# A change to a kernel

A Trainium2 kernel in raw Bass. Each change is traced through the code before it is run; then its result is given, and at the end why.

## The inputs

The reference program's inputs, by name, type and shape:

~~~text
L0_attn_x: float32 [2, 1024, 512]
L0_attn_wq: float32 [512, 4096]
L0_attn_wk: float32 [512, 1024]
L0_attn_wv: float32 [512, 1024]
L0_attn_wo: float32 [4096, 512]
L0_ffn_w12: float32 [1024, 512]
L0_ffn_b12: float32 [1024]
L0_ffn_w3: float32 [512, 512]
L0_ffn_b3: float32 [512]
L0_c: float32 [2, 512]
L0_wmod: float32 [512, 3072]
~~~

## The kernel

This version passes the check below. Parts that the changes do not touch are left out, as marked.

~~~python
from contextlib import ExitStack
import concourse.bass as bass
from concourse import mybir
P = 128
F32 = mybir.dt.float32
F32R = mybir.dt.float32r
U8 = mybir.dt.uint8
ALU = mybir.AluOpType
ACT = mybir.ActivationFunctionType
AX = mybir.AxisListType
EPS = 1e-5
MIN_GATE = 0.25
# ... lines 13 to 35 left out
def adaln_block(nc, x, wq, wk, wv, wo, w12, b12, w3, b3, cond, wmod, cos, sin, x1_spill, out):
    B, SEQ, D = x.shape
    DH = cos.shape[0]
    NKV = wk.shape[1] // DH
    G = wq.shape[1] // DH // NKV
    M = w3.shape[0]
    KT = D // P
    NT = SEQ // P
    CH = 4
    CT = CH * P
    SCALE = float(DH) ** -0.5
    assert (B, NT, KT, G, DH, M, D) == (2, 8, 4, 4, 128, 512, 512)
    STEPS = B * NKV
    with ExitStack() as ctx:
        def sb(name, shape, dt):
            return ctx.enter_context(nc.sbuf_tensor(name, shape, dt))
        def sem(name):
            return ctx.enter_context(nc.semaphore(name))
        base = {}
        def sbr(name, shape, dt):
            base[name] = nc.sbuf_base
            return sb(name, shape, dt)
        def over(name, region, offset, shape, dt):
# ... lines 59 to 65 stand in the diff
        tab = sbr("tab", [P, 2, SEQ], F32)
        bc = sbr("bc", [P, 3, B, D], F32)
        st = sb("st", [P, 5, 512], F32)
        rA = sb("rA", [P, 3, 512], F32)
# ... lines 70 to 72 left out
        pm = sbr("pm", [P, 2, 2, G, P], F32R)
        oT = sbr("oT", [P, 2, G, P], F32R)
        xin = sb("xin", [P, 2, D], F32)
        xh = sbr("xh", [P, 2, D], F32)
        ident = sb("ident", [P, P], F32)
        swapped = sb("swapped", [P, 2, 64], U8)
        modT = sb("modT", [P, 4, KT, B], F32)
# ... lines 80 to 82 left out
        half = sb("half", [P, 1], F32)
        stat = sb("stat", [P, 2, 6], F32)
        hstat = sb("hstat", [P, 6], F32)
        hmv = sb("hmv", [P, 4], F32)
        mv = sb("mv", [P, 2, 4], F32)
        mx = sb("mx", [P, 2, G], F32)
        nb = sb("nb", [P, 2, G], F32)
# ... lines 90 to 116 stand in the diff
             "u_plo", "u_mask", "u_av", "u_ohi", "u_olo", "u_op", "u_y"))
        j_pe, j_act, j_done = sem("j_pe"), sem("j_act"), sem("j_done")
        v_turn, v_half = sem("v_turn"), sem("v_half")
        r_cos, r_sin, r_sum, r_hi = sem("r_cos"), sem("r_sin"), sem("r_sum"), sem("r_hi")
        w_in = [sem(f"w_in{i}") for i in range(5)]
        w_hi, w_lo = sem("w_hi"), sem("w_lo")
        x_in = [sem(f"x_in{i}") for i in range(2)]
        l_stat, l_var, l_rstd, l_norm, l_hi = (sem(n) for n in ("l_stat", "l_var", "l_rstd", "l_norm", "l_hi"))
# ... lines 125 to 140 stand in the diff
            return bass.AP(pS, first, [[1024, P], [512 + step, 2], [256, 2], [1, width]])
        def blocks(q, part):
            return q[:, part].rearrange("p h q -> p (h q)").rearrange("p (t h q) -> p t h q", t=2 * CH, h=G)
        block = ctx.enter_context(nc.Block())
# ... lines 145 to 170 stand in the diff
            if t < 8:
                return x1b[:, t - 4, :]
            return y[:, t - 8, :]
        def ln_dst(L, part):
            if L < NT:
                return hT[:, part, :, L * P:(L + 1) * P]
            return qT[(L // 4) % 2][:, part, :, (L % 4) * P:(L % 4 + 1) * P]
# ... lines 178 to 183 left out
        def _(pe):
# ... lines 185 to 228 left out
            def bank_free(f, per, j, r=None):
                f.wait(j_act, per, j - 1)
                if r is None:
                    f.wait(j_done, per, j - 1)
                elif r:
                    f.wait(r_cos, PER_R, r)
# ... lines 235 to 244 left out
            def turn_v(f, j):
                f.wait(j_act, PER_J, j + 1)
                f.wait(j_done, PER_J, j - 5)
                for t in range(CH):
                    last = nc.tensor.transpose(pXx[:, t * P:(t + 1) * P], rB[:, j % 3, t * P:(t + 1) * P], ident[:])
# ... lines 250 to 262 stand in the diff
                bank_free(Frame(pe, 0), 0, j)
                pe.wait_ge(w_in[W % 5], 16 * (W // 5 + 1))
                for k in range(KT):
                    last = nc.tensor.transpose(pP[j % 2][:, k * P:(k + 1) * P], st[:, W % 5, k * P:(k + 1) * P],
# ... lines 267 to 281 left out
            def slot_late(f, u, b):
                js, second = u // NT, u % NT >= CH
                if u == 5:
# ... lines 285 to 290 stand in the diff
                scores(f, u, b)
                if prev2:
                    p_times_v(f, u - 2, b if u >= 2 else b - 1)
                if prev:
                    trans(f, u - 1)
                jobs()
                if prev2:
                    out_proj(f, u - 2)
                late()
            def weight_pair(u, i):
                if u < NT - 1:
# ... lines 302 to 375 stand in the diff
                        unit_step(f, u, b, lambda: slot_jobs(f, u, b), lambda: slot_late(f, u, b))
                f = Frame(pe, s0 + NKV - 1)
# ... lines 378 to 452 left out
        def _(act):
            def split_weight(f, dst, W, slot):
                f.wait(w_in[slot], 32, 16 * (W // 5 + 1))
                nc.scalar.copy(dst, st[:, slot, :]).then_inc(w_hi, 1)
# ... lines 457 to 472 left out
            def swap(f, j):
                f.wait(j_pe, PER_J, j + 1)
                f.wait(j_done, PER_J, j - 2)
                r = j % 3
                nc.scalar.copy(rB[0:64, r, :], pP[j % 2][64:128, :])
                nc.scalar.copy(rB[64:128, r, :], pP[j % 2][0:64, :]).then_inc(j_act, 1)
            def rope_hi(f, name, ch, j, r):
                f.wait(r_sum, PER_R, r)
                if name == "K":
                    dst, src = kv[:, 0, 0, ch * CT:(ch + 1) * CT], rA[:, j % 3, :]
                else:
                    dst = blocks(qT[ch], 0)[:, :, SLOT[name] - 1, :]
                    src = rA[:, j % 3, :].rearrange("p (t q) -> p t q", q=64)
                nc.scalar.copy(dst, src).then_inc(r_hi, 1)
# ... lines 487 to 490 left out
            def v_hi(f, ch, v):
                f.wait(v_turn, PER_V, v)
                nc.scalar.copy(kv[:, 0, 1, ch * CT:(ch + 1) * CT], pXx[:]).then_inc(v_half, 1)
            def jobs_act(f, u, b, js=0):
# ... lines 495 to 507 left out
                elif t % CH == 2:
                    hi("Q1"), sw("Q2"), sw("Q3")
                else:
# ... lines 511 to 529 stand in the diff
                dst = hT[:, 0, :, i * P:(i + 1) * P] if i < 8 else wp[:, 0, 0:4, (i - 8) * P:(i - 7) * P]
                last = nc.scalar.copy(dst, pP[j % 2][:].rearrange("p (k t) -> p k t", k=KT))
                last.then_inc(j_act, 1)
            def side_act(f, b):
                kind, of = (0, 1) if b == 0 else (2, 0)
# ... lines 535 to 547 left out
            def unit_step(f, u, b, jobs, prev=True, prev2=True, split=True):
# ... lines 549 to 557 left out
                if split and u in (3, 4, 5):
# ... lines 559 to 614 stand in the diff
                    f = Frame(act, s, regs, s0)
# ... lines 616 to 635 left out
            def ff_act(i):
# ... lines 637 to 641 left out
                nc.scalar.activation(pr[:, i % 2].rearrange("p h q -> p (h q)"), bank, ACT.Silu,
                                     bias=b12T[:, mp:mp + 1]).then_inc(f_silu, 1)
# ... lines 644 to 646 left out
                if c == 0 and mp == 0:
# ... lines 648 to 653 stand in the diff
                ff_act(i)
        @block.vector
        def _(dve):
# ... lines 657 to 684 left out
            def rope_cos(f, ch, j):
                f.wait(j_act, PER_J, j + 1)
                f.wait(j_done, PER_J, j - 2)
                nc.vector.tensor_tensor(rA[:, j % 3, :], pP[j % 2][:], tab[:, 0, ch * CT:(ch + 1) * CT],
                                        ALU.mult).then_inc(r_cos, 1)
            def rope_sum(f, j, r):
                f.wait(r_sin, PER_R, r)
                f.wait(r_cos, PER_R, r)
                nc.vector.tensor_tensor(rA[:, j % 3, :], rA[:, j % 3, :], rB[:, j % 3, :], ALU.add
                                        ).then_inc(r_sum, 1)
# ... lines 695 to 703 left out
            def v_lo(f, ch, v):
                f.wait(v_half, PER_V, v)
                nc.vector.tensor_tensor(kv[:, 1, 1, ch * CT:(ch + 1) * CT], pXx[:],
                                        kv[:, 0, 1, ch * CT:(ch + 1) * CT], ALU.subtract).then_inc(j_done, 1)
# ... lines 708 to 732 left out
            def late_dve(f, u, js=0):
                if u % CH == 3:
# ... lines 735 to 745 stand in the diff
                nc.vector.tensor_scalar(mv[:, L % 2, 2:3], mv[:, L % 2, 1:2], EPS, None, ALU.add
# ... lines 747 to 768 stand in the diff
                dst, hi = ((hT[:, a, :, i * P:(i + 1) * P] if i < 8 else wp[:, a, 0:4, (i - 8) * P:(i - 7) * P])
                           for a in (1, 0))
                nc.vector.tensor_tensor(dst, pP[j % 2][:].rearrange("p (k t) -> p k t", k=KT), hi, ALU.subtract
                                        ).then_inc(j_done, 1)
# ... lines 773 to 789 left out
            def split_weight(f, dst, W, slot):
                f.wait(w_hi, PER_W, W + 1)
                nc.vector.tensor_tensor(dst[1], st[:, slot, :], dst[0], ALU.subtract).then_inc(w_lo, 1)
# ... lines 793 to 821 left out
            nc.vector.tensor_tensor(csil[:].rearrange("p k b -> p b k"),
                                    pXx[:, 0:B * KT].rearrange("p (b k) -> p b k", b=B), cT[:, 1], ALU.mult
                                    ).then_inc(s_cdve, 1)
            for a in range(2):
                nc.vector.tensor_copy(swapped[0:64, a, :], rA[0:64, 2, P * a:P * a + 64])
# ... lines 827 to 849 stand in the diff
                                               op1=ALU.mult).then_inc(s_gdve, 1)
# ... lines 851 to 889 stand in the diff
                        unit_step(f, u, b, lambda mid: jobs_dve(f, u, b, mid, js=u // NT),
# ... lines 891 to 908 left out
            p_lo(fl, -1)
# ... lines 910 to 915 stand in the diff
                if i >= 3:
                    dve.wait_ge(f_hi, i - 2)
                    dve.wait_ge(f_lo, i - 2)
                bank = pS[:, 512:1024] if i % 2 == 0 else pAv[:]
# ... lines 920 to 928 left out
            def ff_gate(i):
                dve.wait_ge(f_out, i + 1)
# ... lines 931 to 937 stand in the diff
                if 3 <= i < 11:
# ... lines 939 to 949 left out
        def _(pool):
# ... lines 951 to 976 left out
            def ln_rstd(L):
                pool.wait_ge(l_var, L + 1)
                nc.gpsimd.tensor_tensor(mv[:, L % 2, 3:4], mv[:, L % 2, 2:3], half[:], ALU.pow).then_inc(l_rstd, 1)
# ... lines 980 to 982 left out
            def unit_step(f, u, b, jobs, prev=True):
                if prev:
                    mask(f, u - 1)
                normalise(f, u)
                jobs()
                if u == 4:
                    side_rstd(f)
# ... lines 990 to 996 stand in the diff
                nc.gpsimd.tensor_tensor(y[:, t, :], y[:, t, :], xin[:, xpos[("fin", NT * b + t)] % 2, :],
                                        ALU.add).then_inc(s_fin, 1)
            def spill(t):
                pool.wait_ge(s_fin, t + 1)
                pool.dma_start(x1_spill[t * P:(t + 1) * P, :], y[:, t, :]).then_inc(s_spill[t], 16)
            def clear_y(t):
                pool.wait_ge(s_spill[t], 16)
                pool.memset(y[:, t, :], 0.0).then_inc(s_zero, 1)
            def residual_bias(i):
                if i < NT:
# ... lines 1007 to 1017 stand in the diff
            nc.gpsimd.affine_select(out=rA[:, 2, 0:P], in_=rA[:, 2, 0:P], compare_op=ALU.is_ge, fill=0.0, base=0,
                                    pattern=[[-1, P]], channel_multiplier=1).then_inc(s_const, 1)
            nc.gpsimd.affine_select(out=rA[:, 2, P:2 * P], in_=rA[:, 2, P:2 * P], compare_op=ALU.is_gt, fill=0.0,
                                    base=0, pattern=[[1, P]], channel_multiplier=-1).then_inc(s_const, 1)
            pool.wait_ge(s_const, 5)
# ... lines 1023 to 1044 stand in the diff
                        clear_y(u + 4)
                if b == 1:
# ... lines 1047 to 1067 left out
            finish(fl, -1, 1)
            def ff_residual(i):
# ... lines 1070 to 1075 stand in the diff
                residual_bias(i)
                if i >= 4:
# ... lines 1078 to 1081 left out
        def _(sp):
            def load_piece(f, W, src):
                slot = W % 5
                f.wait(w_lo, PER_W, W - 4)
                f.stand()
                sp.dma_start(st[:, slot, :] if src.shape[-1] == 512 and len(src.shape) == 2 else
                             st[:, slot, :].rearrange("p (k n) -> p k n", k=KT), src).then_inc(w_in[slot], 16)
            def column_piece(w, col):
                return w.rearrange("(k p) n -> p k n", p=P)[:, :, bass.ds(col, DH)]
# ... lines 1091 to 1097 left out
                load_piece(f, W + 5, column_piece(wv, g * DH))
            def load_x(i):
# ... lines 1100 to 1132 stand in the diff
                if b == 1:
                    f.wait(s_zero, 1, 0)
                    f.stand()
                src = x[1, bass.ds(t * P, P), :] if b == 0 else x1_spill[bass.ds(t * P, P), :]
                sp.dma_start(hx[:], src).then_inc(h_in, 16)
# ... lines 1138 to 1146 left out
            for b in range(B):
# ... lines 1148 to 1153 left out
                    store_side(f, b, s - s0)
                f = Frame(sp, s0 + NKV - 1)
# ... lines 1156 to 1177 stand in the diff
                    sp.wait_ge(j_pe, FFN_JOB + i - 5 + 1)
                else:
                    sp.wait_ge(w_lo, W - 4)
# ... lines 1181 to 1186 left out
                    load_x(xpos[("fin", tile)])
                if i == 8:
                    sp.wait_ge(j_done, JB + PER_J * (STEPS - 1) + 5)
                    for t in range(4):
                        sp.wait_ge(s_spill[t], 16)
                    sp.dma_start(x1a[:], x1_spill[0:CT, :].rearrange("(t p) d -> p t d", p=P)
                                 ).then_inc(x1_in[0], 16)
# ... lines 1194 to 1201 stand in the diff
                sp.wait_ge(s_spill[t], 16)
            sp.wait_ge(u_av, PER_U * STEPS)
            sp.dma_start(x1b[:], x1_spill[CT:2 * CT, :].rearrange("(t p) d -> p t d", p=P)).then_inc(x1_in[1], 16)
# ... lines 1205 to 1221 left out
        args.append(nc.dram_tensor(name, a.shape, _mybir.dt.from_np(a.dtype), kind="ExternalInput").ap())
# ... lines 1223 to 1225 left out
    half = dh // 2
# ... lines 1227 to 1235 left out
~~~

## The check

Each version is built for the chip and then run in the instruction-level simulator with its race detector on. The run must end, and the outputs must be finite and agree with the reference within bounds. A version can fail by a data race, a semaphore race, a deadlock, NaN or inf, wrong values, a read of memory that it has not written, or a refusal by the build. The simulator fills memory that was never written with NaN and refuses most reads of bytes that still belong to an earlier tile. The race detector takes semaphore waits and drains, with what follows from them, as order. Queue order serves between TensorE's matmuls and transposes, except in the row-tile case below; on another engine it does not order a compute instruction's write after an earlier compute instruction's read, whatever the distance. It also counts as data races, when nothing orders them, two engines on one PSUM bank and 32-partition quadrant, reads included; two matmuls from different row tiles of one tiling mode into one bank and quadrant; and two Pool instructions in which different Q7 cores both read or both write the same 16 partitions, the cores being counted from each operand's start partition. A wait on an engine's compute instruction covers its earlier compute instructions. Most reads of SBUF or PSUM bytes last written under another tensor's name are refused, padding included.

## Change 1, to the kernel above

~~~diff
--- before.py
+++ after.py
@@ -59,7 +59,7 @@
             return nc.alloc_sbuf_tensor_at(name, shape, dt, offset=base[region] + offset)
         hT = sb("hT", [P, 2, KT, SEQ], F32R)
         wp = sb("wp", [P, 2, 6, 512], F32R)
-        wos = sb("wos", [P, 2, G, D], F32R)
+        wos = sbr("wos", [P, 2, G, D], F32R)
         qT = [sbr(f"qT{i}", [P, 2, G, CT], F32R) for i in range(2)]
         kv = sb("kv", [P, 2, 2, SEQ], F32R)
         y = sbr("y", [P, NT, D], F32)
@@ -90,27 +90,28 @@
         sums = sb("sums", [P, 2, G], F32)
         rs = sb("rs", [P, 2, G], F32)
         wm = [over(f"wm{i}", r, o, [P, KT, 512], F32) for i, (r, o) in enumerate(
-            [("qT0", 0), ("qT0", 8192), ("y", 0), ("qT1", 0), ("qT1", 8192), ("y", 8192)])]
-        grow = over("grow", "oT", 0, [B, 2, D], F32)
+            [("qT0", 0), ("qT0", 8192), ("wos", 0), ("qT1", 0), ("qT1", 8192), ("wos", 8192)])]
+        grow = over("grow", "xh", 0, [B, 2, D], F32)
         crow = over("crow", "pT", 0, [B, 2, D], F32)
         gmag = over("gmag", "pm", 0, [B, D], F32)
-        sel = over("sel", "xh", 0, [B, B, P], F32)
         c8 = over("c8", "pm", 7168, [B * KT, P], F32)
         hx = over("hx", "bc", 4096, [P, D], F32)
         hm = over("hm", "bc", 6144, [P, D], F32)
         hs = over("hs", "bc", 8192, [P, 2, KT, P], F32R)
         h_dram = [nc.dram_tensor(f"h_dram{i}", (P, 2, KT, SEQ), F32, kind="Internal").ap() for i in range(B)]
-        g_dram = nc.dram_tensor("g_dram", (1, 2 * B * D), F32, kind="Internal").ap()
+        g_dram = nc.dram_tensor("g_dram", (2, B, D), F32, kind="Internal").ap()
         x1a = over("x1a", "tab", 0, [P, CH, D], F32)
         x1b = over("x1b", "pm", 0, [P, CH, D], F32)
         pS = ctx.enter_context(nc.psum_tensor("pS", [P, 1024], F32))
         pTr, pAv, pOp, pXx, pP0, pP1 = (ctx.enter_context(nc.psum_tensor(n, [P, 512], F32))
                                         for n in ("pTr", "pAv", "pOp", "pXx", "pP0", "pP1"))
         pP = [pP0, pP1]
-        s_const, s_tab, s_b3, s_c = sem("s_const"), sem("s_tab"), sem("s_b3"), sem("s_c")
+        s_const, s_b12, s_c = sem("s_const"), sem("s_b12"), sem("s_c")
+        s_tab = [sem(f"s_tab{i}") for i in range(2)]
         s_wm = [sem(f"s_wm{i}") for i in range(6)]
-        s_cT, s_cact, s_cdve, s_row, s_rowc, s_mod, s_modT, s_gdve, s_gate, s_bc = (sem(n) for n in (
-            "s_cT", "s_cact", "s_cdve", "s_row", "s_rowc", "s_mod", "s_modT", "s_gdve", "s_gate", "s_bc"))
+        s_wmk = [[sem(f"s_wmk{i}{k}") for k in range(KT)] for i in range(2)]
+        s_cT, s_cact, s_cdve, s_row, s_rowc, s_mod, s_modT, s_gdve, s_bias = (sem(n) for n in (
+            "s_cT", "s_cact", "s_cdve", "s_row", "s_rowc", "s_mod", "s_modT", "s_gdve", "s_bias"))
         (u_scores, u_fill, u_merge, u_max, u_nbias, u_exp, u_rsum, u_norm, u_trans, u_phi, u_plo, u_mask, u_av,
          u_ohi, u_olo, u_op, u_y) = (sem(n) for n in (
              "u_scores", "u_fill", "u_merge", "u_max", "u_nbias", "u_exp", "u_rsum", "u_norm", "u_trans", "u_phi",
@@ -125,16 +126,20 @@
         h_in, h_stat, h_var, h_rstd, h_norm, h_tr, h_act, h_hi, h_lo, h_store = (sem(n) for n in (
             "h_in", "h_stat", "h_var", "h_rstd", "h_norm", "h_tr", "h_act", "h_hi", "h_lo", "h_store"))
         h_ld = [sem(f"h_ld{i}") for i in range(2)]
-        g_in = sem("g_in")
+        g_out, ga_in, g_in = sem("g_out"), sem("ga_in"), sem("g_in")
+        x0_in = [sem(f"x0_in{i}") for i in range(NT)]
+        l_tr, l_act, l_dve, l_chunk0, l_chunk1 = (sem(n) for n in ("l_tr", "l_act", "l_dve", "l_chunk0", "l_chunk1"))
         s_gated, s_fin, s_zero = sem("s_gated"), sem("s_fin"), sem("s_zero")
         s_spill = [sem(f"s_spill{i}") for i in range(NT)]
         x1_in = [sem(f"x1_in{i}") for i in range(2)]
         f_pe, f_silu, f_x4, f_hi, f_lo, f_out, f_gated, f_res, f_resb = (sem(n) for n in (
             "f_pe", "f_silu", "f_x4", "f_hi", "f_lo", "f_out", "f_gated", "f_res", "f_resb"))
         s_store = [sem(f"s_store{i}") for i in range(5)]
-        ROW_BLOCK = [0, 1, 2, 5, 3, 4]
-        row_banks = [bank[0:B, :] for bank in (pTr, pAv, pOp, pAv, pTr, pOp)]
-        gate_banks = [pAv[:], pOp[:], pXx[:], pAv[:]]
+        ROW_BLOCK = [0, 1, 3, 4, 2, 5]
+        row_banks = [bank[0:B, :] for bank in (pTr, pAv, pTr, pAv, pOp, pXx)]
+        ln_banks = [pP0[:], pP1[:], pS[:, 0:512], pS[:, 512:1024], pTr[:], pAv[:], pOp[:], pXx[:]]
+        def l_acted(L):
+            return L + 1 if L < 3 else L
         def window(a, hp):
             return 512 * a + 256 * hp
         def halves(first, step, width):
@@ -145,26 +150,18 @@
         SLOT = {"K": 0, "Q0": 1, "Q1": 2, "Q2": 3, "Q3": 4, "V": 5}
         JOBS_OF_U = [("K", "Q0"), ("Q1",), ("Q2", "Q3"), ("V",)]
         PER_J, PER_U, PER_W, PER_R, PER_V = 12, NT, 10, 10, 2
-        JB = 14
+        JB = 6
         def batch_of(s0):
             return s0 // NKV
         LN0, LN_TILES = 14, 8
         FFN_JOB = JB + PER_J * STEPS - 6
-        xseq = [("ln", t) for t in range(NT)] + [("fin", t) for t in range(B * NT)]
+        xseq = [("fin", t) for t in range(B * NT)]
         xpos = {e: i for i, e in enumerate(xseq)}
         def x_arrived(eng, e):
             i = xpos[e]
             eng.wait_ge(x_in[i % 2], 16 * (i // 2 + 1))
         def ln_job(L):
-            if L < 4:
-                return L
-            if L < 8:
-                return 6 + L
             return FFN_JOB + 12 + L - NT
-        def ln_src(L):
-            if L < NT:
-                return xin[:, xpos[("ln", L)] % 2, :]
-            return x1_tile(L)
         def x1_tile(t):
             if t < 4:
                 return x1a[:, t, :]
@@ -250,13 +247,21 @@
                 last.then_inc(v_turn, 1)
             def ln_transpose(L):
                 j = ln_job(L)
-                r = SLOT["Q3"] + 1 if L == 4 else 0
-                bank_free(Frame(pe, 0), 0, j, r)
+                bank_free(Frame(pe, 0), 0, j, 0)
                 pe.wait_ge(l_norm, L + 1)
                 for k in range(KT):
                     last = nc.tensor.transpose(pP[j % 2][:, k * P:(k + 1) * P], xh[:, L % 2, k * P:(k + 1) * P],
                                                ident[:])
                 last.then_inc(j_pe, 1)
+            def first_transpose(L):
+                pe.wait_ge(l_norm, L + 1)
+                if L in (4, 5):
+                    pe.wait_ge(s_rowc, L - 3)
+                if L == 7:
+                    pe.wait_ge(s_modT, 1)
+                for k in range(KT):
+                    last = nc.tensor.transpose(ln_banks[L][:, k * P:(k + 1) * P], y[:, L, k * P:(k + 1) * P], ident[:])
+                last.then_inc(l_tr, 1)
             def weight_transpose(i):
                 j = FFN_JOB + i
                 W = 10 * STEPS + i
@@ -285,6 +290,8 @@
                     side_transpose(f)
                 if u % NT == 7:
                     f.wait(h_act, 1, 1)
+                if u == 3 and b == 0:
+                    pe.wait_ge(s_gdve, 6)
                 if u % CH == 3:
                     turn_v(f, JB + (6 if second else 0) + PER_J * js + SLOT["V"])
             def unit_step(f, u, b, jobs, late=lambda: None, prev=True, prev2=True):
@@ -302,74 +309,74 @@
                     weight_transpose(4 * (u - CH) + i)
             def mod_row(r):
                 w = ROW_BLOCK[r]
-                pe.wait_ge(s_wm[w], 16)
+                if r >= 2:
+                    pe.wait_ge(s_wm[w], 16)
+                if r in (2, 3, 4):
+                    pe.wait_ge(l_act, l_acted(r + 2))
                 if r == 5:
-                    pe.wait_ge(s_gdve, 3)
+                    pe.wait_ge(s_modT, 2)
+                    pe.wait_ge(j_done, 6)
                 for k in range(KT):
+                    if r < 2:
+                        pe.wait_ge(s_wmk[r][k], 16)
                     last = nc.tensor.matmul(row_banks[r], csil[:, k, :], wm[w][:, k, :],
                                             start=(k == 0), stop=(k == KT - 1))
                 last.then_inc(s_row, 1)
-            def mod_columns(kind, copied):
-                for i in range(2):
-                    pe.wait_ge(s_rowc, copied + i)
-                    for k in range(KT):
-                        at = 8 * (kind + i) + 2 * k
-                        last = nc.tensor.transpose(pXx[:, at:at + B], crow[:, i, k * P:(k + 1) * P], ident[0:B, 0:B])
+            def mod_columns(kind):
+                pe.wait_ge(s_rowc, kind + 1)
+                if kind == 2:
+                    pe.wait_ge(l_act, l_acted(7))
+                for k in range(KT):
+                    at = 8 * kind + 2 * k
+                    last = nc.tensor.transpose(pXx[:, at:at + B], crow[:, kind % 2, k * P:(k + 1) * P], ident[0:B, 0:B])
                 last.then_inc(s_mod, 1)
             pe.wait_ge(s_const, 5)
             pe.wait_ge(s_c, 16)
             nc.tensor.transpose(pXx[:, 0:B * KT], c8[:], ident[0:B * KT, 0:B * KT]).then_inc(s_cT, 1)
             pe.wait_ge(s_cdve, 3)
             mod_row(0)
-            ln_transpose(0)
-            ln_transpose(1)
+            first_transpose(0)
+            first_transpose(1)
+            mod_columns(0)
             mod_row(1)
-            mod_columns(0, 1)
-            ln_transpose(2)
-            ln_transpose(3)
+            first_transpose(2)
+            first_transpose(3)
+            mod_columns(1)
+            f0 = Frame(pe, 0)
+            pe.wait_ge(l_chunk0, 4)
+            for name in SLOT:
+                j = SLOT[name]
+                if name == "V":
+                    first_transpose(7)
+                project(f0, name, 0, j, j + 1, j - 1 if j >= 2 else None)
+                if name in ("Q0", "Q1", "Q2"):
+                    first_transpose(3 + j)
             mod_row(2)
-            pe.wait_ge(j_done, 4)
-            f0 = Frame(pe, 0)
-            for name in SLOT:
-                project(f0, name, 0, 4 + SLOT[name], SLOT[name] + 1, SLOT[name] - 1 if SLOT[name] >= 2 else None)
-            mod_row(3)
-            turn_v(f0, 9)
-            ln_transpose(4)
-            ln_transpose(5)
-            mod_row(4)
-            ln_transpose(6)
-            mod_row(5)
-            ln_transpose(7)
-            def gates(pair):
-                for i in (2 * pair, 2 * pair + 1):
-                    if i == 0:
-                        pe.wait_ge(s_gdve, 7)
-                    if i == 2:
-                        pe.wait_ge(s_modT, 2)
-                    if i == 3:
-                        pe.wait_ge(s_bc, 1)
-                    nc.tensor.matmul(gate_banks[i], sel[:, i % 2, :], grow[:, i // 2, :], start=True, stop=True
-                                     ).then_inc(s_gate, 1)
             regs = loop_registers(pe, "pe", (PER_J, PER_U, PER_W, 1))
             for b in range(B):
                 s0 = b * NKV
                 f = Frame(pe, s0)
                 def first_jobs(u):
-                    if b == 0:
-                        if u == 0:
-                            pe.wait_ge(j_done, 10)
-                            mod_columns(2, 3)
-                        gates(u)
-                    if u == 0:
-                        if b == 0:
-                            pe.wait_ge(j_done, ln_job(7) + 1)
-                        else:
-                            pe.wait_ge(h_ld[1], 32)
+                    if b == 0 and u == 0:
+                        mod_row(3)
+                        pe.wait_ge(l_chunk1, 4)
+                    if b == 0 and u == 1:
+                        mod_row(4)
+                    if b == 1 and u == 0:
+                        pe.wait_ge(h_ld[1], 32)
                     slot_jobs(f, u, b)
+                def first_late(u):
+                    if b == 0 and u == 0:
+                        mod_columns(2)
+                        mod_columns(3)
+                        pe.wait_ge(s_modT, 2)
+                        turn_v(f, SLOT["V"])
+                    if b == 0 and u == 1:
+                        mod_row(5)
                 for u in range(2):
-                    unit_step(f, u, b, lambda: first_jobs(u), prev=b > 0 or u > 0, prev2=b > 0)
+                    unit_step(f, u, b, lambda: first_jobs(u), lambda: first_late(u), prev=b > 0 or u > 0, prev2=b > 0)
                 if b == 0:
-                    pe.wait_ge(s_bc, 4)
+                    pe.wait_ge(s_gdve, 3)
                 with nc.tensor.Fori(s0, s0 + NKV - 1) as s:
                     f = Frame(pe, s, regs, s0)
                     for u in range(2, NT + 2):
@@ -511,19 +518,23 @@
                     hi("Q2"), hi("Q3"), v_copy(f, jb + 5), v_hi(f, ch, PER_V * js + (2 if a else 3))
             def ln_act(L):
                 j = ln_job(L)
-                kind, b = (0, 0) if L < NT else (2, 1)
                 act.wait_ge(j_pe, j + 1)
-                if j >= 3:
-                    act.wait_ge(j_done, j - 2)
+                act.wait_ge(j_done, j - 2)
                 for k in range(KT):
                     last = nc.scalar.activation(rA[:, j % 3, k * P:(k + 1) * P], pP[j % 2][:, k * P:(k + 1) * P],
-                                                ACT.Identity, bias=modT[:, kind, k, b:b + 1],
-                                                scale=modT[:, kind + 1, k, b:b + 1])
+                                                ACT.Identity, bias=modT[:, 2, k, 1:2], scale=modT[:, 3, k, 1:2])
                 last.then_inc(j_act, 1)
-                if L < 4:
-                    return
                 act.wait_ge(j_act, j + 1)
                 nc.scalar.copy(ln_dst(L, 0), rA[:, j % 3, :].rearrange("p (k t) -> p k t", k=KT)).then_inc(l_hi, 1)
+            def first_act(L):
+                act.wait_ge(l_tr, L + 1)
+                for k in range(KT):
+                    last = nc.scalar.activation(y[:, L, k * P:(k + 1) * P], ln_banks[L][:, k * P:(k + 1) * P],
+                                                ACT.Identity, bias=modT[:, 0, k, 0:1], scale=modT[:, 1, k, 0:1])
+                last.then_inc(l_act, 1)
+                if L >= 4:
+                    act.wait_ge(l_act, l_acted(L))
+                    nc.scalar.copy(ln_dst(L, 0), y[:, L, :].rearrange("p (k t) -> p k t", k=KT)).then_inc(l_hi, 1)
             def weight_tr_act(i):
                 j = FFN_JOB + i
                 act.wait_ge(j_pe, j + 1)
@@ -559,56 +570,51 @@
                     splits(f, u, b)
             act.dma_start(c8[:], cond.rearrange("b (k p) -> (b k) p", p=P)).then_inc(s_c, 16)
             for i in (0, 1):
-                act.dma_start(wm[i][:], wmod[:, i * D:(i + 1) * D].rearrange("(k p) n -> p k n", p=P)
-                              ).then_inc(s_wm[i], 16)
+                for k in range(KT):
+                    act.dma_start(wm[i][:, k, :], wmod[k * P:(k + 1) * P, i * D:(i + 1) * D]).then_inc(s_wmk[i][k], 16)
             act.wait_ge(s_cT, 1)
             nc.scalar.activation(cT[:, 0].rearrange("p b k -> p (b k)"), pXx[:, 0:B * KT], ACT.Exp, scale=-1.0
                                  ).then_inc(s_cact, 1)
             def row_copy(r, slot):
                 act.wait_ge(s_row, r + 1)
                 nc.scalar.copy(crow[:, slot, :], row_banks[r]).then_inc(s_rowc, 1)
-            def gate_copies(pair):
-                for i in (2 * pair, 2 * pair + 1):
-                    act.wait_ge(s_gate, i + 1)
-                    nc.scalar.copy(bc[:, i // 2, i % 2, :], gate_banks[i]).then_inc(s_bc, 1)
             f0 = Frame(act, 0)
             row_copy(0, 0)
             row_copy(1, 1)
             split_weight(f0, wp[:, 0, 0, :], 0, 0)
             act.wait_ge(s_modT, 1)
-            for L in range(4):
-                ln_act(L)
-            for k in range(1, 6):
-                split_weight(f0, wp[:, 0, k, :], k, k % 5)
+            for L in range(3):
+                first_act(L)
+            split_weight(f0, wp[:, 0, 1, :], 1, 1)
+            split_weight(f0, wp[:, 0, 2, :], 2, 2)
             for name in SLOT:
-                j = 4 + SLOT[name]
-                if name != "V":
-                    swap(f0, j)
-                if name not in ("K",):
-                    prev_name = list(SLOT)[SLOT[name] - 1]
-                    rope_hi(f0, prev_name, 0, j - 1, SLOT[prev_name] + 1)
+                j = SLOT[name]
                 if name == "V":
                     v_copy(f0, j)
-                    v_hi(f0, 0, 1)
-            for L in range(4, 7):
-                ln_act(L)
-            act.wait_ge(s_mod, 1)
-            row_copy(4, 0)
-            ln_act(7)
-            row_copy(5, 1)
+                else:
+                    swap(f0, j)
+                if j:
+                    rope_hi(f0, list(SLOT)[j - 1], 0, j - 1, j)
+                if j < 3:
+                    split_weight(f0, wp[:, 0, j + 3, :], j + 3, (j + 3) % 5)
+                if j >= 2:
+                    first_act(2 + j)
+            row_copy(2, 0)
             regs = loop_registers(act, "act", (PER_J, PER_U, PER_W, PER_V, 32, 1, 16))
             for b in range(B):
                 s0 = b * NKV
                 f = Frame(act, s0)
                 def first_jobs(u):
-                    if b == 0:
-                        gate_copies(u)
+                    if b == 0 and u == 1:
+                        act.wait_ge(s_row, 4)
                     jobs_act(f, u, b)
+                    if b == 0 and u == 0:
+                        row_copy(3, 1)
+                        v_hi(f, 0, 1)
                 for u in range(2):
                     unit_step(f, u, b, lambda: first_jobs(u), prev=s0 > 0 or u > 0, prev2=s0 > 0)
                 if b == 0:
-                    act.wait_ge(s_bc, 6)
-                    act.dma_start(g_dram, bc[0:1, 1:3].rearrange("a g b d -> a (g b d)")).then_inc(h_store, 16)
+                    act.wait_ge(s_row, 6)
                 else:
                     act.wait_ge(s_modT, 2)
                 with nc.scalar.Fori(s0, s0 + NKV - 1) as s:
@@ -648,6 +654,7 @@
                     act.wait_ge(u_op, PER_U * STEPS)
                 x4 = wos if c % 2 == 0 else kv[:].rearrange("p i a (m t) -> p i (a m) t", m=2)
                 nc.scalar.copy(x4[:, 0, mp, :], rB[:, i % 3, :]).then_inc(f_hi, 1)
+            act.wait_ge(s_b12, 16)
             for i in range(16):
                 if 4 <= i < 12:
                     ln_act(4 + i)
@@ -735,11 +742,12 @@
                     a = u % NT < CH
                     v_lo(f, 1 if a else 0, PER_V * js + (2 if a else 3))
             def ln_stats(L):
+                src = y[:, L % NT, :]
                 if L < NT:
-                    x_arrived(dve, ("ln", L))
+                    dve.wait_ge(x0_in[L], 16)
                 else:
                     dve.wait_ge(s_fin, L + 1)
-                nc.vector.bn_stats(stat[:, L % 2, :], ln_src(L)).then_inc(l_stat, 1)
+                nc.vector.bn_stats(stat[:, L % 2, :], src).then_inc(l_stat, 1)
                 dve.wait_ge(l_stat, 2 * L + 1)
                 nc.vector.bn_aggr(mv[:, L % 2, 0:2], stat[:, L % 2, :]).then_inc(l_stat, 1)
                 dve.wait_ge(l_stat, 2 * L + 2)
@@ -747,22 +755,31 @@
                                         ).then_inc(l_var, 1)
             def ln_apply(L):
                 dve.wait_ge(l_rstd, L + 1)
-                if L >= 2:
+                if L >= NT + 2:
                     dve.wait_ge(j_pe, ln_job(L - 2) + 1)
-                nc.vector.tensor_scalar(xh[:, L % 2, :], ln_src(L), mv[:, L % 2, 0:1], mv[:, L % 2, 3:4],
+                src = y[:, L % NT, :]
+                nc.vector.tensor_scalar(src if L < NT else xh[:, L % 2, :], src, mv[:, L % 2, 0:1], mv[:, L % 2, 3:4],
                                         ALU.subtract, ALU.mult).then_inc(l_norm, 1)
-            def ln_norm(L):
-                ln_stats(L)
-                ln_apply(L)
             def ln_lo(L):
                 j = ln_job(L)
-                if L < 4:
-                    dve.wait_ge(j_act, j + 1)
-                    nc.vector.tensor_copy(ln_dst(L, 0), rA[:, j % 3, :].rearrange("p (k t) -> p k t", k=KT)
-                                          ).then_inc(l_hi, 1)
-                dve.wait_ge(l_hi, L + 1)
+                dve.wait_ge(l_hi, L - 3)
                 nc.vector.tensor_tensor(ln_dst(L, 1), rA[:, j % 3, :].rearrange("p (k t) -> p k t", k=KT),
                                         ln_dst(L, 0), ALU.subtract).then_inc(j_done, 1)
+            def first_tile(L):
+                if L == 3:
+                    dve.wait_ge(l_tr, L + 1)
+                    for k in range(KT):
+                        last = nc.vector.tensor_scalar(y[:, L, k * P:(k + 1) * P], ln_banks[L][:, k * P:(k + 1) * P],
+                                                       modT[:, 1, k, 0:1], modT[:, 0, k, 0:1], ALU.mult, ALU.add)
+                    last.then_inc(l_dve, 1)
+                    dve.wait_ge(l_dve, 1)
+                else:
+                    dve.wait_ge(l_act, l_acted(L))
+                done = 2 if L == 3 else 3 + L
+                h = y[:, L, :].rearrange("p (k t) -> p k t", k=KT)
+                nc.vector.tensor_copy(ln_dst(L, 0), h).then_inc(l_dve, 1)
+                dve.wait_ge(l_dve, done)
+                nc.vector.tensor_tensor(ln_dst(L, 1), h, ln_dst(L, 0), ALU.subtract).then_inc(l_chunk0, 1)
             def weight_tr_lo(i):
                 j = FFN_JOB + i
                 dve.wait_ge(j_act, j + 1)
@@ -827,23 +844,32 @@
                 nc.vector.tensor_copy(swapped[64:128, a, :], rA[64:128, 2, P * a + 64:P * a + P]
                                       ).then_inc(s_cdve, 1)
             f0 = Frame(dve, 0)
+            ln_stats(0), ln_stats(1)
             for L in range(4):
-                ln_norm(L)
+                ln_apply(L)
+                if L < 2:
+                    ln_stats(L + 2)
             def mod_out(kind):
-                nc.vector.tensor_copy(modT[:, kind], pXx[:, 8 * kind:8 * kind + 8].rearrange(
-                    "p (k b) -> p k b", k=KT))
-                return nc.vector.tensor_scalar(modT[:, kind + 1], pXx[:, 8 * kind + 8:8 * kind + 16].rearrange(
-                    "p (k b) -> p k b", k=KT), 1.0, None, ALU.add)
-            dve.wait_ge(s_mod, 1)
-            mod_out(0).then_inc(s_modT, 1)
-            split_weight(f0, (wp[:, 0, 0, :], wp[:, 1, 0, :]), 0, 0)
-            for L in range(4):
-                ln_lo(L)
-            for k in range(1, 6):
+                dve.wait_ge(s_mod, kind + 1)
+                at = pXx[:, 8 * kind:8 * kind + 8].rearrange("p (k b) -> p k b", k=KT)
+                if kind % 2 == 0:
+                    nc.vector.tensor_copy(modT[:, kind], at)
+                else:
+                    nc.vector.tensor_scalar(modT[:, kind], at, 1.0, None, ALU.add).then_inc(s_modT, 1)
+            def split_first(k):
                 split_weight(f0, (wp[:, 0, k, :], wp[:, 1, k, :]), k, k % 5)
+            mod_out(0)
+            mod_out(1)
+            dve.wait_ge(s_modT, 1)
+            first_tile(3)
+            split_first(0)
+            for L in range(3):
+                first_tile(L)
+            split_first(1)
+            split_first(2)
             def gate_row(gate):
-                bank, g = row_banks[2 + gate], grow[:, gate, :]
-                dve.wait_ge(s_row, gate + 3)
+                bank, g = row_banks[4 + gate], grow[:, gate, :]
+                dve.wait_ge(s_row, gate + 5)
                 nc.vector.tensor_scalar(g, bank, 0.0, 0.5, ALU.is_ge, ALU.subtract).then_inc(s_gdve, 1)
                 dve.wait_ge(s_gdve, 3 * gate + 1)
                 nc.vector.scalar_tensor_tensor(out=gmag[:], in0=g, scalar=4.0, in1=bank, op0=ALU.mult,
@@ -851,39 +877,38 @@
                 dve.wait_ge(s_gdve, 3 * gate + 2)
                 nc.vector.scalar_tensor_tensor(out=g, in0=gmag[:], scalar=2 * MIN_GATE, in1=g, op0=ALU.max,
                                                op1=ALU.mult).then_inc(s_gdve, 1)
-            gate_row(0)
-            dve.wait_ge(s_tab, 32)
             names = list(SLOT)
+            ln_stats(4)
+            ln_apply(4)
+            dve.wait_ge(s_tab[0], 32)
             for i in range(5):
-                rope_cos(f0, 0, 4 + i)
+                rope_cos(f0, 0, i)
+                if i < 3:
+                    split_first(3 + i)
                 if i:
-                    rope_lo(f0, names[i - 1], 0, 3 + i, i)
-                rope_sum(f0, 4 + i, i + 1)
-                if i in (2, 3):
-                    ln_apply(2 + i)
-                if i in (1, 2):
-                    ln_stats(3 + i)
-            rope_lo(f0, "Q3", 0, 8, 5)
-            v_lo(f0, 0, 1)
-            ln_stats(6), ln_lo(4), ln_apply(6), ln_stats(7), gate_row(1), ln_lo(5), ln_apply(7), ln_lo(6), ln_lo(7)
-            nc.vector.tensor_copy(sel[:], ident[0:B, 0:B].unsqueeze(2).to_broadcast([B, B, P])).then_inc(s_gdve, 1)
+                    rope_lo(f0, names[i - 1], 0, i - 1, i)
+                if i < 3:
+                    ln_stats(5 + i)
+                rope_sum(f0, i, i + 1)
+                if i < 3:
+                    ln_apply(5 + i)
+            rope_lo(f0, "Q3", 0, 4, 5)
+            dve.wait_ge(s_tab[1], 32)
             regs = loop_registers(dve, "dve", (PER_J, PER_U, PER_W, PER_V, 1, 16))
             for b in range(B):
                 s0 = b * NKV
                 f = Frame(dve, s0)
-                def first_jobs(u, mid):
+                def first_late(u):
                     if (b, u) == (0, 0):
-                        dve.wait_ge(s_mod, 2)
-                        mod_out(2).then_inc(s_modT, 1)
-                    jobs_dve(f, u, b, mid)
+                        mod_out(2)
+                        mod_out(3)
+                        v_lo(f, 0, 1)
+                    if (b, u) == (0, 1):
+                        gate_row(0)
+                        gate_row(1)
                 for u in range(2):
-                    unit_step(f, u, b, lambda mid: first_jobs(u, mid), prev=s0 > 0 or u > 0, prev2=s0 > 0)
-                if b == 0:
-                    dve.wait_ge(s_bc, 4)
-                    dve.wait_ge(s_b3, 48)
-                    for i in range(B):
-                        nc.vector.tensor_tensor(bc[:, 2, i, :], bc[:, 2, i, :], bc[:, 1, i, :], ALU.mult
-                                                ).then_inc(s_bc, 1)
+                    unit_step(f, u, b, lambda mid: jobs_dve(f, u, b, mid), lambda: first_late(u), prev=s0 > 0 or u > 0,
+                              prev2=s0 > 0)
                 with nc.vector.Fori(s0, s0 + NKV - 1) as s:
                     f = Frame(dve, s, regs, s0)
                     for u in range(2, NT + 2):
@@ -910,6 +935,7 @@
             add_y(fl, -2, 1)
             result_lo(fl, -1)
             add_y(fl, -1, 1)
+            dve.wait_ge(s_b12, 16)
             def ff_x4(i):
                 mp = i % 4
                 dve.wait_ge(f_silu, i + 1)
@@ -931,7 +957,7 @@
                 if i >= 5:
                     dve.wait_ge(s_store[i % 5], 16 * (i // 5))
                 if i == 0:
-                    dve.wait_ge(g_in, 16)
+                    dve.wait_ge(g_in, 48)
                 nc.vector.tensor_tensor(st[:, i % 5, :], [pOp, pXx][i % 2][:], bc[:, 1, i // 8, :], ALU.mult
                                         ).then_inc(f_gated, 1)
             for i in range(16):
@@ -990,7 +1016,7 @@
             def finish(f, u, b):
                 t = u % NT
                 f.wait(u_y, PER_U, u + 2)
-                pool.wait_ge(s_bc, 2)
+                pool.wait_ge(ga_in, 16)
                 nc.gpsimd.tensor_tensor(y[:, t, :], y[:, t, :], bc[:, 0, b, :], ALU.mult).then_inc(s_gated, 1)
                 x_arrived(pool, ("fin", NT * b + t))
                 pool.wait_ge(s_gated, NT * b + t + 1)
@@ -1007,11 +1033,11 @@
                     pool.wait_ge(x1_in[i // CH], 16)
                 else:
                     pool.wait_ge(l_norm, i + 1)
-                pool.wait_ge(g_in, 16)
+                pool.wait_ge(s_bias, B)
                 nc.gpsimd.tensor_tensor(x1_tile(i), x1_tile(i), bc[:, 2, i // NT, :], ALU.add).then_inc(f_resb, 1)
             pool.memset(ident[:], 0.0).then_inc(s_const, 1)
             pool.memset(rA[:, 2, 0:2 * P], 1.0).then_inc(s_const, 1)
-            pool.memset(half[:], -0.5)
+            pool.memset(half[:], -0.5).then_inc(h_store, 16)
             pool.wait_ge(s_const, 2)
             nc.gpsimd.affine_select(out=ident[:], in_=ident[:], compare_op=ALU.not_equal, fill=1.0, base=0,
                                     pattern=[[-1, P]], channel_multiplier=1).then_inc(s_const, 1)
@@ -1023,22 +1049,33 @@
             for L in range(4):
                 ln_rstd(L)
             f0 = Frame(pool, 0)
-            pool.wait_ge(s_tab, 32)
-            for j in range(4, 9):
+            pool.wait_ge(s_tab[0], 32)
+            def first_lo(L):
+                pool.wait_ge(l_hi, L - 3)
+                nc.gpsimd.tensor_tensor(ln_dst(L, 1), y[:, L, :].rearrange("p (k t) -> p k t", k=KT), ln_dst(L, 0),
+                                        ALU.subtract).then_inc(l_chunk1, 1)
+            for j in range(5):
+                if j < 4:
+                    ln_rstd(4 + j)
                 rope_sin(f0, 0, j)
-                if j in (5, 6):
-                    ln_rstd(j - 1)
-            ln_rstd(6)
-            ln_rstd(7)
-            pool.wait_ge(s_row, 4)
-            pool.memset(y[:, 0:NT // 2], 0.0).then_inc(u_y, 1)
-            pool.memset(y[:, NT // 2:NT], 0.0).then_inc(s_zero, NKV - 1)
+                if j >= 3:
+                    first_lo(1 + j)
+            first_lo(6)
+            first_lo(7)
+            pool.wait_ge(s_tab[1], 32)
+            pool.wait_ge(l_chunk0, 4)
+            pool.wait_ge(l_chunk1, 4)
+            def clear_all():
+                pool.memset(y[:, 0:NT // 2], 0.0).then_inc(u_y, 1)
+                pool.memset(y[:, NT // 2:NT], 0.0).then_inc(s_zero, NKV - 1)
             regs = loop_registers(pool, "pool", (PER_J, PER_U, 1))
             for b in range(B):
                 s0 = b * NKV
                 f = Frame(pool, s0)
                 for u in range(2):
                     unit_step(f, u, b, lambda: jobs_pool(f, u, b), prev=s0 > 0 or u > 0)
+                    if b == 0 and u == 0:
+                        clear_all()
                     if b == 1:
                         finish(f, u - 2, 0)
                         spill(u + 5)
@@ -1070,6 +1107,9 @@
                 pool.wait_ge(f_gated, i + 1)
                 pool.wait_ge(f_resb, i + 1)
                 nc.gpsimd.tensor_tensor(st[:, i % 5, :], st[:, i % 5, :], x1_tile(i), ALU.add).then_inc(f_res, 1)
+            pool.wait_ge(g_in, 48)
+            for i in range(B):
+                nc.gpsimd.tensor_tensor(bc[:, 2, i, :], bc[:, 2, i, :], bc[:, 1, i, :], ALU.mult).then_inc(s_bias, 1)
             for i in range(16):
                 if 3 <= i < 11:
                     ln_rstd(5 + i)
@@ -1100,33 +1140,36 @@
                 kind, t = xseq[i]
                 if i >= 2:
                     before, tb = xseq[i - 2]
-                    sp.wait_ge(l_norm if before == "ln" else s_fin, tb + 1)
+                    sp.wait_ge(s_fin, tb + 1)
                 sp.dma_start(xin[:, i % 2, :], x[t // NT, (t % NT) * P:(t % NT + 1) * P, :]
                              ).then_inc(x_in[i % 2], 16)
-            for i in range(4):
-                load_x(i)
             f0 = Frame(sp, 0)
-            load_piece(f0, 0, column_piece(wk, 0))
+            def load_first(L):
+                sp.dma_start(y[:, L, :], x[0, L * P:(L + 1) * P, :]).then_inc(x0_in[L], 16)
+            def load_tab(ch):
+                at = slice(ch * CT, (ch + 1) * CT)
+                sp.dma_start(tab[:, 0, at], cos[:, at]).then_inc(s_tab[ch], 16)
+                sp.dma_start(tab[:, 1, at], sin[:, at]).then_inc(s_tab[ch], 16)
             def load_wmod(i):
                 sp.dma_start(wm[i][:], wmod[:, i * D:(i + 1) * D].rearrange("(k p) n -> p k n", p=P)
                              ).then_inc(s_wm[i], 16)
-            for h in range(G):
+            for L in range(4):
+                load_first(L)
+            load_piece(f0, 0, column_piece(wk, 0))
+            load_piece(f0, 1, column_piece(wq, 0))
+            load_tab(0)
+            load_first(4), load_first(5)
+            load_piece(f0, 2, column_piece(wq, DH))
+            load_first(6), load_first(7)
+            for h in range(2, G):
                 load_piece(f0, 1 + h, column_piece(wq, h * DH))
-                if h == 1:
-                    load_wmod(ROW_BLOCK[2])
-            sp.dma_start(tab[:, 0, :], cos).then_inc(s_tab, 16)
-            sp.dma_start(tab[:, 1, :], sin).then_inc(s_tab, 16)
-            load_x(4), load_x(5)
             load_piece(f0, 5, column_piece(wv, 0))
-            for i in ROW_BLOCK[3:]:
-                load_wmod(i)
-            for b in range(B):
-                sp.dma_start(bc[:, 2, b, :], b3.rearrange("(a n) -> a n", a=1).broadcast_to([P, D])
-                             ).then_inc(s_b3, 16)
+            load_wmod(ROW_BLOCK[2])
+            load_tab(1)
+            for r in (3, 4, 5):
+                load_wmod(ROW_BLOCK[r])
             sp.dma_start(b12T[:], b12.rearrange("(m p) -> p m", p=P),
-                         allow_slow_non_contiguous=True).then_inc(s_b3, 16)
-            for i in range(6, 8):
-                load_x(i)
+                         allow_slow_non_contiguous=True).then_inc(s_b12, 16)
             def load_side(f, b, t):
                 f.wait(h_store, 16, 16)
                 f.stand()
@@ -1156,22 +1199,27 @@
                 load_wo(f, NKV - 1)
                 load_side(f, b, NKV - 1)
                 if b == 1:
-                    load_x(16), load_x(17)
+                    load_x(8), load_x(9)
                 if b == 0:
+                    sp.wait_ge(s_gdve, 6)
+                    sp.dma_start(g_dram.rearrange("g b d -> b g d"), grow[:]).then_inc(g_out, 16)
+                    sp.wait_ge(g_out, 16)
+                    sp.dma_start(bc[:, 0].rearrange("p b d -> p (b d)"), g_dram[0].rearrange(
+                        "b d -> (b d)").unsqueeze(0).broadcast_to([P, B * D])).then_inc(ga_in, 16)
                     sp.wait_ge(j_pe, JB + PER_J * (NKV - 1))
                     load_h(hT[:, :, :, 0:CT], 0, 0, (0, 1, 2, 3))
-                    load_x(8), load_x(9)
+                    load_x(0), load_x(1)
                     load_piece(f, 10, column_piece(wk, 0))
                     for h in range(G):
                         load_piece(f, 11 + h, column_piece(wq, h * DH))
-                    load_x(10), load_x(11)
+                    load_x(2), load_x(3)
                     load_piece(f, 15, column_piece(wv, 0))
                     sp.wait_ge(j_pe, JB + PER_J * (NKV - 1) + 6)
                     load_h(hT[:, :, :, CT:CT + 3 * P], 0, 1, (4, 5, 6))
-                    load_x(12), load_x(13)
+                    load_x(4), load_x(5)
                     store_side(f, 0, NKV - 1)
                     load_h(hT[:, :, :, CT + 3 * P:SEQ], 0, 1, (7,))
-                    load_x(14), load_x(15)
+                    load_x(6), load_x(7)
             for i in range(12):
                 W = 10 * STEPS + i
                 if W - 5 >= 10 * STEPS:
@@ -1194,8 +1242,11 @@
             store_side(Frame(sp, STEPS - 1), 1, NKV - 1)
             sp.wait_ge(u_scores, PER_U * STEPS)
             load_h(qT[1][:], 1, 1, (4, 5, 6, 7))
-            sp.dma_start(bc[:, 1:3].rearrange("p g b d -> p (g b d)"), g_dram.broadcast_to([P, 2 * B * D])
-                         ).then_inc(g_in, 16)
+            sp.dma_start(bc[:, 1].rearrange("p b d -> p (b d)"), g_dram[1].rearrange(
+                "b d -> (b d)").unsqueeze(0).broadcast_to([P, B * D])).then_inc(g_in, 16)
+            for b in range(B):
+                sp.dma_start(bc[:, 2, b, :], b3.rearrange("(a n) -> a n", a=1).broadcast_to([P, D])
+                             ).then_inc(g_in, 16)
             for tile in (14, 15):
                 load_x(xpos[("fin", tile)])
             for t in range(4, 8):
~~~

### Trace

1. Hunks in order.
- `wos` becomes an `sbr` region. wm2 and wm5 move from `y` to `wos`, `grow` moves to `xh`, and `sel` is dropped.
- `g_dram` becomes (2, B, D). New semaphores: s_tab[2], s_wmk, s_b12, s_bias, g_out, ga_in, x0_in, l_tr, l_act, l_dve, l_chunk0/1. s_gate and s_bc go.
- ROW_BLOCK, row_banks and ln_banks (all eight PSUM banks) are new. JB goes from 14 to 6.
- TensorE: `first_transpose`, per-kind `mod_columns`, new `mod_row` waits, no `gates`.
- ScalarE: `first_act`, a reordered prologue, no `gate_copies`.
- VectorE: `first_tile`, `mod_out` per kind, gate rows in unit 1.
- Pool: `first_lo`, `clear_all`, the bias product, a `half` increment of 16 on h_store.
- SP: x loads straight into `y`, halves of `tab`, a gate round trip through DRAM.

2. Do the overlays fit? `wos` is 2*4*512*4 = 16384 bytes a partition, and each wm is 4*512*4 = 8192, so offsets 0 and 8192 fill it. `grow` is 2*512*4 = 4096 bytes, the size of `xh` (2*512*4). `gmag` takes 2048 bytes of pm, and c8 sits at 7168 to 7680. They fit.

3. Who overwrites the wm bytes? wm0/wm1 lie in qT0. ScalarE runs `row_copy(0, 0)` and `row_copy(1, 1)`, which wait s_row 1 and 2, before any `rope_hi` into qT0. wm3/wm4 lie in qT1 and are rows 2 and 3. ScalarE has `act.wait_ge(s_row, 4)` before its unit-1 jobs. Some unit-0 job lines are left out; the visible pattern (Q1 copied at t%CH == 2) puts the Q0 copy at unit 1. wm2/wm5 are rows 4 and 5, and `act.wait_ge(s_row, 6)` stands before the loop whose units 2 to 5 call `splits`. These are ordered.

4. Banks pTr, pAv and pOp. Row 0 uses pTr, and `first_transpose(4)` uses it next: wait s_rowc >= 1. Row 1 uses pAv, then L=5: s_rowc >= 2. Row 2 returns to pTr after l_act >= l_acted(4) = 4; the increments for L = 0, 1, 2, 4 make 4. Row 3 (pAv) needs 5 and row 4 (pOp) needs 6. L=3 is read by VectorE, from pS[:, 512:1024], and not by ScalarE, which matches l_acted. VectorE's reads of L=3 precede l_chunk0, and TensorE waits `l_chunk0, 4`. Closed.

5. pP0 and pP1. `first_transpose(0)` and (1) fill them, ScalarE reads them, and `first_tile(0)`/`(1)` wait l_act. TensorE's `pe.wait_ge(l_chunk0, 4)` before the first `project` covers those reads.

6. pXx, the shared bank. First user: the c8 transpose, read by ScalarE and VectorE, with `pe.wait_ge(s_cdve, 3)` afterwards. Next user: `mod_columns(0)`, which waits `s_rowc, 1`, writes columns 0, 2, 4, 6 (width B = 2, so 0:8) and raises s_mod to 1. Then TensorE runs:
- `mod_row(1)`, waiting on s_wmk[1][k];
- `first_transpose(2)` and `(3)`, waiting l_norm 3 and 4;
- `mod_columns(1)`, waiting `pe.wait_ge(s_rowc, 2)` and writing pXx 8:16.

VectorE runs `ln_apply(0..3)`, the last raising l_norm to 4, then `mod_out(0)`. That waits `dve.wait_ge(s_mod, 1)` and executes `nc.vector.tensor_copy(modT[:, kind], at)` with `at = pXx[:, 0:8]`.

7. Is there an edge from the `mod_out(0)` read to the `mod_columns(1)` writes? The candidates are TensorE's waits between the two. s_rowc 2 comes from ScalarE's `row_copy(1, 1)`, which waits only s_row 2. l_norm 4 comes from `ln_apply(3)`, which stands before `mod_out(0)` in VectorE order, so it cannot cover it. s_wmk comes from DMAs issued without a wait on VectorE. s_modT is waited on by TensorE only from `first_transpose(7)`, later. `mod_out(0)` itself carries no increment. No edge in that direction.

8. The other direction: does `mod_out(0)` wait for `mod_columns(1)`? It waits s_mod >= 1, which `mod_columns(0)` satisfies. Only `mod_out(1)` waits s_mod 2. No edge either way.

9. Do disjoint columns save it? pXx is [P, 512] F32, one 2 KiB bank. Both accesses cover all 128 partitions. The Trainium skill's PSUM page says collisions are by bank and quadrant, not address: a TensorE write with a VectorE read of disjoint columns of one bank raises PSUM_COLLISION, and the bank must be guarded by semaphore. The check counts the same as a data race. The removed form transposed both kinds, incremented s_mod once, and had VectorE wait before either read; that protection is gone.

10. It recurs in unit 0: `mod_columns(2)` raises s_mod to 3, `mod_out(2)` reads pXx 16:24, and `mod_columns(3)` writes 24:32 after only `s_rowc, 4`, from `row_copy(3, 1)`. ScalarE has no wait there on `mod_out(2)`. `pe.wait_ge(s_modT, 2)` stands after both. A second unordered pair.

11. Remaining places. In h_store, the memset of `half` gives the 16 that ScalarE's DMA used to give; its later reads follow `s_const, 5`, raised by later Pool instructions, and the early rstd chain leads to any side store. `clear_all` follows l_chunk0 4 and l_chunk1 4, so x's bytes in `y` are consumed. `grow` in `xh`: VectorE writes it in unit 1, after the c path, while first tiles now normalise in place in `y`; SP reads it after s_gdve 6, and side and later `xh` uses are partly unseen. Pool's product in bc waits `g_in, 48`, all three DMAs. The `s_row, 4` wait on ScalarE is served by `mod_row(3)` ahead of `slot_jobs`, so no cycle appears there.

12. Weighing. Overlay moves, row banks and counts hold where visible. The split of mod_columns and mod_out leaves TensorE writing pXx while VectorE may read the same bank, with no path between them in either direction. It lies in the prologue, ahead of anything else suspected, and no left-out line sits between the quoted ones. The forecast is a data race on pXx.

Verdict before the run: it fails with a data race (chance of passing: 6 in 100).

### Result

The version failed with a data race.

~~~text
PsumBankConflict: PSUM bank conflict (core 0): PE WRITE(pXx) and the earlier DVE READ(pXx) both use PSUM bank 5, partitions 0-31, and nothing orders them: the earlier instruction is DVE instruction #24 and engine PE is only synchronized with DVE instructions through #23.
Prior Instruction I-4673 : DVE TensorCopy wait:S[s_mod]>=1 out=[dt.float32@modT_set:[[32, 128], [1, 8]]] in=[dt.float32@pXx_set:[[512, 128], [1, 8]]] 
Current Instruction I-113 :  PE Matmult wait:S[s_rowc]>=2 out=[dt.float32@pXx_set+8:[[512, 128], [1, 2]]] in=[dt.float32@ident_set:[[128, 2], [1, 2]], dt.float32@crow_56_set+512:[[1024, 2], [1, 128]]] start_tensor_calc=True stop_tensor_calc=True is_transpose=True tile_size=(32, 128) tile_position=(0, 0) 
~~~

## Trying a fix

Steps 6 to 9 found this fault: `mod_out(0)` is DVE #24, whose read needs only `s_mod` 1; `mod_columns(1)` is the PE write at pXx+8, behind `s_rowc` 2 alone. Step 10's pair is the same slip. One wait for both columns of a pair, before its first read, closes both. Likely also `gmag` in `pm` meets Pool's masks; it moves.

~~~diff
--- before.py
+++ after.py
@@ -94,5 +94,5 @@
         grow = over("grow", "xh", 0, [B, 2, D], F32)
         crow = over("crow", "pT", 0, [B, 2, D], F32)
-        gmag = over("gmag", "pm", 0, [B, D], F32)
+        gmag = over("gmag", "bc", 0, [B, D], F32)
         c8 = over("c8", "pm", 7168, [B * KT, P], F32)
         hx = over("hx", "bc", 4096, [P, D], F32)
@@ -851,5 +851,5 @@
                     ln_stats(L + 2)
             def mod_out(kind):
-                dve.wait_ge(s_mod, kind + 1)
+                dve.wait_ge(s_mod, kind // 2 * 2 + 2)
                 at = pXx[:, 8 * kind:8 * kind + 8].rearrange("p (k b) -> p k b", k=KT)
                 if kind % 2 == 0:
~~~

The DVE reads now follow `s_mod` 2 and 4, so each pair of PE writes is complete; the next PE user of pXx waits for `s_modT`. No cycle appears at `mod_columns(1)`, since it waits for nothing behind `mod_out`. The 2048 bytes of `gmag` lie below `hx`, and SP fills them only after `s_gdve` 6. The late `v_lo` against the counts of `j_done`, partly in left-out lines, is the main risk that another fault was hidden. Chance of passing: 60 in 100.

The patched version deadlocked.

~~~text
DeadlockException: Deadlock detected!
simulate(): machine quiescent with 12 timeline(s) still parked — deadlock:
  Core 0: ACT waits for PE, PE waits for DVE, DVE waits for ACT.
  The program has branches, so an instruction said to be still to come may never run.
  Core 0: ACT is stuck at I-3525 (EventSemaphore, just before kernel.py:484): j_pe (Sem145) is 7 and must be >= 8. PE I-282 (Matmult, kernel.py:185) would add 1, but comes 12 instructions after I-270, where PE is stuck; 60 more instructions would add to it.
  Core 0: PE is stuck at I-270 (EventSemaphore, just before kernel.py:183): j_done (Sem147) is 5 and must be >= 6. DVE I-4803 (TensorTensor, kernel.py:713) would add 1, but comes 4 instructions after I-4796, where DVE is stuck; 62 more instructions would add to it.
  Core 0: DVE is stuck at I-4796 (EventSemaphore, just before kernel.py:695): j_act (Sem146) is 7 and must be >
~~~

### A second try, on top of the first

The run shows the first fault gone and a deadlock that it hid. PE waits for `j_done` 6, likely `bank_free` for job 7, Q0 of unit 0. The five `rope_lo` calls give 5; the sixth increment is `v_lo(f, 0, 1)`. The change placed that after `jobs_dve`, where DVE waits for `j_act`, now 7 and likely to reach 8 through `swap` of job 7. ACT waits for `j_pe` 8, that is, for the projection PE has not begun. `turn_v` and `v_hi` likewise stand behind these jobs. V must be finished before unit 0, in all three engines, as before the change. `turn_v` then needs `first_act(7)` to have read pXx, and `mod_columns(2)` needs `v_lo` to have read it.

~~~diff
--- before.py
+++ after.py
@@ -326,5 +326,5 @@
                 pe.wait_ge(s_rowc, kind + 1)
                 if kind == 2:
-                    pe.wait_ge(l_act, l_acted(7))
+                    pe.wait_ge(j_done, 6)
                 for k in range(KT):
                     at = 8 * kind + 2 * k
@@ -353,4 +353,6 @@
                     first_transpose(3 + j)
             mod_row(2)
+            pe.wait_ge(l_act, l_acted(7))
+            turn_v(f0, SLOT["V"])
             regs = loop_registers(pe, "pe", (PER_J, PER_U, PER_W, 1))
             for b in range(B):
@@ -371,5 +373,4 @@
                         mod_columns(3)
                         pe.wait_ge(s_modT, 2)
-                        turn_v(f, SLOT["V"])
                     if b == 0 and u == 1:
                         mod_row(5)
@@ -601,4 +602,5 @@
                     first_act(2 + j)
             row_copy(2, 0)
+            v_hi(f0, 0, 1)
             regs = loop_registers(act, "act", (PER_J, PER_U, PER_W, PER_V, 32, 1, 16))
             for b in range(B):
@@ -611,5 +613,4 @@
                     if b == 0 and u == 0:
                         row_copy(3, 1)
-                        v_hi(f, 0, 1)
                 for u in range(2):
                     unit_step(f, u, b, lambda: first_jobs(u), prev=s0 > 0 or u > 0, prev2=s0 > 0)
@@ -894,4 +895,5 @@
                     ln_apply(5 + i)
             rope_lo(f0, "Q3", 0, 4, 5)
+            v_lo(f0, 0, 1)
             dve.wait_ge(s_tab[1], 32)
             regs = loop_registers(dve, "dve", (PER_J, PER_U, PER_W, PER_V, 1, 16))
@@ -903,5 +905,4 @@
                         mod_out(2)
                         mod_out(3)
-                        v_lo(f, 0, 1)
                     if (b, u) == (0, 1):
                         gate_row(0)
~~~

PE turns V after `mod_row(2)`, ACT copies it after `row_copy(2, 0)`, and DVE subtracts it after Q3. None of these waits for a job of unit 0, so `j_done` reaches 6 before Q0. On pXx the order is tile 7, V, modulation columns, row 5, each behind the previous reader. The risk is what the deadlock still hid: `xh`, the `h_store` increment or the tail in unit order, partly in left-out lines. Chance of passing: 62 in 100.

The patched version passed the check.

The runs confirm both orders: the pXx race went with the first try, the deadlock with the second. The patched version, not run on a chip, cures both faults. It gives up V's place in unit 0, one part of the change. "V must be finished before unit 0" is too strong: ahead of Q0's projection would do. No run tested the `gmag` move alone; the need for it rests on left-out lines. So does the reading that PE stood in `bank_free` for job 7: `bank_free` is printed, but `project`, which would call it, is not. The message on DVE is cut off before its count, so its wait for `j_act` 8 is inferred. The `s_modT` 2 wait left in `first_late` repeats `mod_row(5)`'s.

## Why change 1 failed

PSUM accesses by two engines are ordered by bank and quadrant, not by address, as the check and the skill's PSUM page have it. Before the change, both kinds were transposed ahead of a single `s_mod` increment, so each read followed both writes. That page measured a TensorE write against a VectorE read, disjoint columns included, as PSUM_COLLISION with mostly wrong reads, so on a chip the read can return wrong data when the two overlap in time (not run).

The second fault has another rule: work that supplies a count must not stand, in its own engine's order, behind work that cannot proceed until that count is reached. Before the change `turn_v(f0, 9)`, `v_hi(f0, 0, 1)` and `v_lo(f0, 0, 1)` all stood in the prologue, so V was counted before unit 0 asked for it.

The trace in hindsight. The forecast was right. Steps 7 to 9 decided it: no edge in either direction, and disjoint columns do not help.

Step 10's second pair, `mod_out(2)` against `mod_columns(3)`, was never reported: the first run stopped at the first pair, and the patched version closes both by the same wait.

The trace did not follow `j_done` into unit 0. Five `rope_lo` calls leave it at 5, and `v_lo(f, 0, 1)` came after that unit's jobs. Step 11 looked for a cycle only at the `s_row` 4 wait, so the deadlock went unseen. Step 12's statement that the counts hold where visible therefore claimed more than had been checked.

Step 2 tested `gmag` for size only ("They fit"). `gate_row` had moved into unit 1, where Pool's `mask(f, u - 1)` runs. A clash over `pm` there is possible, but the lines of `mask` are left out and no run tested it.

Steps 3 and 11 leaned partly on left-out lines.

To carry over. When one producer increment that covered several PSUM writes is split so that the consumer starts after the first, check that the remaining writes to that bank and quadrant are ordered against the early read, even at disjoint columns. When a job is moved later, check that nothing now ahead of it waits for its count, directly or through another engine.
